# A change to a kernel

A Trainium2 kernel in raw Bass. Each change is traced through the code before it is run; then its result is given, and at the end why.

## The inputs

The reference program's inputs, by name, type and shape:

~~~text
x: float32 [16, 64, 512]
ctx_4096: float32 [16, 64, 512]
pos_BxS2: int32 [16, 64]
mask_BxSxS2_ik0: int32 [16, 64, 64]
mask_1x1xSxS2_ff0: float32 [1, 1, 64, 64]
g_xattn: float32 [2]
g_ffn: float32 [2]
L0_xattn_Wq: float32 [512, 4096]
L0_xattn_Wk: float32 [512, 1024]
L0_xattn_Wv: float32 [512, 1024]
L0_xattn_Wo: float32 [4096, 512]
L0_ffn_gate_w: float32 [16, 512]
L0_ffn_u: float32 [896, 512]
L0_ffn_g: float32 [896, 512]
L0_ffn_d: float32 [512, 896]
L1_xattn_Wq: float32 [4096, 512]
L1_xattn_Wk: float32 [1024, 512]
L1_xattn_Wv: float32 [1024, 512]
L1_xattn_Wo: float32 [512, 4096]
L1_xattn_q_norm_w: float32 [128]
L1_xattn_k_norm_w: float32 [128]
L1_ffn_A: float32 [4, 16, 512]
L1_ffn_B: float32 [4, 512, 16]
L1_ffn_Wr: float32 [4, 512]
~~~

## The kernel

This version passes the check below. Parts that the changes do not touch are left out, as marked.

~~~python
from contextlib import ExitStack
import concourse.bass as bass
import numpy as np
from concourse import mybir
P = 128
B, S, E = 16, 64, 512
T = B * S
NT = T // P
KC = E // P
H, G, D = 32, 8, 128
J = H // G
GB = 4
# ... lines 13 to 47 left out
def build(nc, x, ctx_t, pos, mask0, mask1, gate_in, wq0, wq1, wk0, wk1, wv0, wv1, wo0, wo1, up_t, rglu_t, down_t,
# ... lines 49 to 62 left out
    with stack:
# ... lines 64 to 634 left out
        def before_closing(lay, g, h):
            return isinstance(g, int) and (g, h) == (G - 1, 1)
# ... lines 637 to 649 left out
        def att_shift(eng, lay, u):
            c = att[lay]
            eng.wait_ge(*c("s_max", u + 1))
            sc = s_sb.rearrange("p (n k) -> p n k", k=QB)
            eng.tensor_tensor(sc, sc, wide(mx_c[:, :], QB), ALU.subtract).then_inc(c["s_shifted"], 1)
        def att_normalise(eng, lay, u):
            c = att[lay]
            eng.wait_ge(*c("p_rec", u + 1))
            pr = p_sb.rearrange("p (n k) -> p n k", k=QB)
            eng.tensor_tensor(pr, pr, wide(p_rec[:, :], QB), ALU.mult).then_inc(c["p_normed"], 1)
# ... lines 660 to 745 left out
        def att_pe(pe, lay, beside):
# ... lines 747 to 824 left out
            def step(g, h, do_project, do_score, do_finish, next_wq):
                us, up = 2 * g + h - 1, 2 * g + h - 2
                if before_closing(lay, g, h):
# ... lines 828 to 862 left out
                if do_score and lay:
# ... lines 864 to 871 left out
                if do_score and lay == 0:
# ... lines 873 to 929 left out
        def att_act(act, lay, beside):
# ... lines 931 to 981 left out
            def step(g, h, do_project, do_score, do_finish, next_wq):
# ... lines 983 to 1009 left out
                query_ahead = do_score and do_project and lay and h == 0 and not (isinstance(g, int) and g == 1)
                if query_ahead:
                    queries(uq, 0, 0)
                if do_score and lay:
                    norms(us)
                for j in range(J):
                    if second_first_scores(lay, g, h) and j == 2:
                        exponentials(us)
                    if j == (1 + lay if values_ahead(lay, g, h) and not before_closing(lay, g, h) else 3) and do_finish:
                        if lay == 0 and before_closing(lay, g, h):
# ... lines 1020 to 1022 left out
                        if lay and before_closing(lay, g, h):
# ... lines 1024 to 1034 left out
                if do_score and not (before_closing(lay, g, h) or second_first_scores(lay, g, h)):
# ... lines 1036 to 1044 left out
                if lay == 0 and before_closing(lay, g, h):
                    output_copy(up, 0)
                if do_score:
                    probs_high(us)
                if before_closing(lay, g, h):
# ... lines 1050 to 1068 left out
            else:
                lora_x_act(act, 0)
            for n in range(4):
                out_high(last, n)
            beside(1, -1)
            if lay:
                return
            ln_sd(act, lns[1], 0)
            for t in range(PAIRS):
                for i in LN_BESIDE[t]:
                    ln_high(act, lns[1], i)
                beside(1, t)
        def att_pool(pool, lay):
            c = att[lay]
            def wo_low(g, j):
                pool.wait_ge(*c("wo_hi", 4 * g + j + 1))
                hi, lo = wo_parts(lay, g, j)
                nc.gpsimd.tensor_tensor(lo, wo_raw[:, j, :], hi.bitcast(F32), ALU.subtract).then_inc(c["wo_lo"], 1)
            def rotate(u, h, j):
                pool.wait_ge(*c("q_read", 4 * u + j + 1))
                if isinstance(u, int) and (u, j) == (0, 0):
                    pool.wait_ge(kv["k_spilled"], 16 * KEY_SPILLS[4])
                nc.gpsimd.tensor_tensor(qT[:, h, j, :], q_t1[:, j % 2, :], q_t2[:, j % 2, :], ALU.add).then_inc(c["q_rot"], 1)
            def step(g, h, do_project, do_score, do_finish, next_wq):
                uq, us = 2 * g + h, 2 * g + h - 1
                def added(j):
                    if do_project and lay == 0:
                        rotate(uq, h, j)
                def split(wo, wq):
                    for j in wo if do_finish and h == 0 and not (isinstance(g, int) and g == 1) else ():
                        wo_low(g - 1, j)
                    for j in wq if next_wq else ():
                        att_wq_low(pool, lay, g + 1, j)
                if first_scores(lay, g, h):
                    att_shift(pool, lay, us)
                    added(0)
                    split((), (0,))
                    att_normalise(pool, lay, us)
                    added(1)
                    split((), (1,))
                    added(2)
                    split((), (2,))
                    added(3)
                    split((), (3,))
                    return
                if second_first_scores(lay, g, h):
                    for j in range(J):
                        att_wq_low(pool, lay, 1, j)
                    lora_center(pool)
                    return
                if lay and isinstance(g, int) and (g, h) == (0, 0):
                    for j in range(J):
                        wo_low(0, j)
                    return
                if lay == 0 and isinstance(g, int) and (g, h) == (1, 0):
                    added(0)
                    for j in range(J):
                        wo_low(0, j)
                    added(1)
                    att_shift(pool, lay, us)
                    added(2)
                    att_normalise(pool, lay, us)
                    added(3)
                    att_probs_low(pool, lay, us)
                    return
                if lay == 0 and before_closing(lay, g, h):
                    att_shift(pool, lay, us)
                    wo_low(G - 1, 2)
                    added(0)
                    wo_low(G - 1, 3)
                    added(1)
                    att_normalise(pool, lay, us)
                    added(2)
                    added(3)
                    return
                if before_closing(lay, g, h):
                    wo_low(G - 1, 2)
                    wo_low(G - 1, 3)
                split((0, 1), ())
                added(0)
# ... lines 1149 to 1165 stand in the diff
                    wo_low(G - 1, 0)
                    wo_low(G - 1, 1)
                if do_score and lay == 0 and not before_closing(lay, g, h):
                    att_probs_low(pool, lay, us)
            if lay:
                pool.wait_ge(*c("mask_in", 16))
            att_steps(pool, step)
            if lay:
                lora_pool(pool)
            else:
                for t in range(PAIRS - 1):
                    if t == 2:
                        pool.wait_ge(*c("s_shifted", 2 * G))
                    pool.wait_ge(*c("y_added", 4 * (2 * G - 3) + t + 1))
                    nc.gpsimd.tensor_tensor(x_sb[:, PAIRS + t, :], x_sb[:, PAIRS + t, :], wo_raw[:, t, :], ALU.add).then_inc(c["x_part"], 1)
                pool.wait_ge(*c("p_lo", 2 * G))
        def att_dve(dve, lay, beside):
            c = att[lay]
            def rotate(u, h, j):
                n = 4 * u + j
                dve.wait_ge(*c("q_done", n + 1))
                if not (isinstance(u, int) and n < 2):
                    dve.wait_ge(*c("q_rot", n - 1))
                elif n == 0:
                    dve.wait_ge(kv["k_t"], NT * NB)
                tok = slice(h * HALF, (h + 1) * HALF)
                half = D // 2
                nc.vector.tensor_tensor(q_t1[:, j % 2, :], ps_q[j % 2][:, :], cos_q[:, tok], ALU.mult).then_inc(c["q_cos"], 1)
                nc.vector.tensor_tensor(q_t2[0:half, j % 2, :], ps_q[j % 2][half:D, :], sin_q[half:D, tok], ALU.mult).then_inc(c["q_cos"], 1)
                nc.vector.tensor_tensor(q_t2[half:D, j % 2, :], ps_q[j % 2][0:half, :], sin_q[0:half, tok], ALU.mult).then_inc(c["q_read"], 1)
            def turn_scores(u, h):
                dve.wait_ge(*c("scored", u + 1))
                nc.vector.transpose(s_sb[:, :], ps_s[:, :]).then_inc(c["s_turned"], 1)
                if lay == 0 and not (isinstance(u, int) and u == 2 * G - 1):
                    att_mask(dve, lay, u, h)
            def turn_sums(u, h):
                dve.wait_ge(*c("ssq", u + 1))
                nc.vector.transpose(r_t[:, :], sums_bank(h)[:, :]).then_inc(c["ssq_t"], 1)
                if isinstance(u, int) and u == 2 * G - 1:
                    return
                dve.wait_ge(*c("ssq_t", u + 1))
                if not (isinstance(u, int) and u == 0):
                    dve.wait_ge(*c("r_ln", u))
                sums_of = r_t.rearrange("p (n q) -> p n q", q=QB)
                for k in range(4):
                    for qh in range(2):
                        src = 2 * (k // 2) + qh
                        last = nc.vector.tensor_copy(r_s[k * QB:(k + 1) * QB, qh * NQ // 2:(qh + 1) * NQ // 2],
                                                     sums_of[src * QB:(src + 1) * QB, :, 0])
                last.then_inc(c["ssq_all"], 1)
            def scale_scores(u):
                dve.wait_ge(*c("r_q", u + 1))
                dve.wait_ge(*c("s_turned", u + 1))
                sc = s_sb.rearrange("p (n a k) -> p n a k", a=2, k=QB)
                factors = r_q.rearrange("p (a n) -> p n a", a=2).unsqueeze(3).to_broadcast([P, NQ // 2, 2, QB])
                nc.vector.tensor_tensor(sc, sc, factors, ALU.mult).then_inc(c["s_scaled"], 1)
            def with_other(dst, src, op):
                for k in range(4):
                    own, other = slice(k * QB, (k + 1) * QB), slice((k ^ 1) * QB, ((k ^ 1) + 1) * QB)
                    last = nc.vector.tensor_tensor(dst[own, :], src[own, :], src[other, :], op)
                return last
            def maxima(u):
                dve.wait_ge(*c("s_masked", u + 1))
                nc.vector.tensor_reduce(mx_a[:, :], s_sb.rearrange("p (n k) -> p n k", k=QB), AX, ALU.max).then_inc(c["mx_part"], 1)
                dve.wait_ge(*c("mx_part", u + 1))
                with_other(mx_c, mx_a, ALU.max).then_inc(c["s_max"], 1)
            def sums(u):
                dve.wait_ge(*c("p_exp", u + 1))
                nc.vector.tensor_reduce(sm_a[:, :], p_sb.rearrange("p (n k) -> p n k", k=QB), AX, ALU.add).then_inc(c["sm_part"], 1)
                dve.wait_ge(*c("sm_part", u + 1))
                with_other(sm_c, sm_a, ALU.add).then_inc(c["sm_all"], 1)
                dve.wait_ge(*c("sm_all", u + 1))
                nc.vector.reciprocal(p_rec[:, :], sm_c[:, :]).then_inc(c["p_rec"], 1)
            def turn_probs(u):
                dve.wait_ge(*c("p_normed", u + 1))
                if lay == 0 and isinstance(u, int) and u == 0:
                    dve.wait_ge(kv["v_late"], LATE_SPILLS)
                nc.vector.transpose(pT[:, :], p_sb[:, :]).then_inc(c["p_turned"], 1)
            def out_low(u, n):
                half, par = divmod(n, 2)
# ... lines 1246 to 1248 left out
                                        o_hi[part].bitcast(F32), ALU.subtract).then_inc(c["o_lo"], 1)
            def add_output(u, h, t):
                n = 4 * u + t
                dve.wait_ge(*c("y_done", n + 1))
                if not (isinstance(u, int) and u == 0):
                    dve.wait_ge(*c("y_added", 4 * u if not (isinstance(u, int) and u == 2 * G - 2) else 4 * u - 4))
                i = h * PAIRS + t
                if lay == 0 and isinstance(u, int) and u == 2 * G - 1 and t < PAIRS - 1:
                    dve.wait_ge(c["x_part"], t + 1)
                nc.vector.scalar_tensor_tensor(x_sb[:, i, :], out_bank(u, t)[:, :], gates[:, lay:lay + 1], x_sb[:, i, :],
                                               ALU.mult, ALU.add).then_inc(c["y_added"], 1)
            def step(g, h, do_project, do_score, do_finish, next_wq):
                uq, us, up = 2 * g + h, 2 * g + h - 1, 2 * g + h - 2
                if before_closing(lay, g, h):
                    return
                def rotated(j):
                    if do_project and lay == 0:
                        rotate(uq, h, j)
                def end(t):
                    if do_finish:
                        add_output(up, h, t)
                if first_scores(lay, g, h):
                    turn_scores(us, 1 - h)
                    maxima(us)
                    rotated(0)
                    kv_values_lo(dve, LATE, 5)
                    sums(us)
                    rotated(1)
                    kv_values_lo(dve, LATE, 6)
                    kv_values_lo(dve, LATE, 7)
                    rotated(2)
                    rotated(3)
                    turn_probs(us)
                    return
                if second_first_scores(lay, g, h):
                    turn_sums(us, 1 - h)
                    turn_scores(us, 1 - h)
                    scale_scores(us)
                    dve.wait_ge(*c("mask_in", 16))
                    att_mask(dve, lay, us, 1 - h)
                    maxima(us)
                    att_shift(dve, lay, us)
                    sums(us)
                    att_normalise(dve, lay, us)
                    turn_probs(us)
                    turn_sums(us + 1, h)
                    att_probs_low(dve, lay, us)
                    return
                if lay == 0 and isinstance(g, int) and (g, h) == (0, 0):
                    kv_values_lo(dve, LATE, 0)
                    kv_values_lo(dve, LATE, 1)
                    rotated(0)
                    rotated(1)
                    kv_values_lo(dve, LATE, 2)
                    rotated(2)
                    rotated(3)
                    kv_values_lo(dve, LATE, 3)
                    kv_values_lo(dve, LATE, 4)
                    return
                if lay == 0 and isinstance(g, int) and (g, h) == (1, 0):
                    rotated(0)
                    att_probs_low(dve, lay, up)
                    rotated(1)
                    turn_scores(us, 1 - h)
                    out_low(up, 0)
                    out_low(up, 1)
                    maxima(us)
                    rotated(2)
                    out_low(up, 2)
                    out_low(up, 3)
                    sums(us)
                    rotated(3)
                    turn_probs(us)
                    for t in range(PAIRS):
                        end(t)
                    return
                rotated(0)
                if do_score:
                    if lay and not (isinstance(g, int) and (g, h) == (1, 0)):
                        turn_sums(us, 1 - h)
# ... lines 1329 to 1347 stand in the diff
                if do_score:
                    turn_probs(us)
                if lay == 0 and last_group(g, h):
                    turn_scores(2 * G - 2, 0)
                end(3)
                if lay == 0 and last_group(g, h):
                    maxima(2 * G - 2)
                if do_score and lay:
                    att_probs_low(dve, lay, us)
            if lay:
                dve.wait_ge(*c("qk_in", 16))
                nc.vector.tensor_tensor(qk_w[:, :], qk_in[:, 0:1], qk_in[:, 1:2], ALU.mult).then_inc(c["qk_w"], 1)
                ln_stat(dve, lns[2], NT - 1, lambda i: (moe["x_added"], i + 1))
                ln_rs(dve, lns[2], 1)
                ln_second(dve, lns[2])
            att_steps(dve, step)
            last, ln = 2 * G - 1, lns[2 * lay + 1]
            added = lambda i: c("y_added", 2 * (G - 1) * PAIRS + i + 1)
            if lay:
                turn_sums(last - 1, 0)
                turn_scores(last - 1, 0)
                scale_scores(last - 1)
            else:
                rotate(last, 1, 0)
                rotate(last, 1, 1)
                sums(last - 1)
            if lay:
                maxima(last - 1)
            out_low(last - 2, 0)
            out_low(last - 2, 1)
            if lay:
                out_low(last - 2, 2)
                out_low(last - 2, 3)
                sums(last - 1)
                add_output(last - 2, 1, 0)
                turn_sums(last, 1)
                turn_probs(last - 1)
                turn_scores(last, 1)
                scale_scores(last)
                att_probs_low(dve, lay, last - 1)
            else:
                rotate(last, 1, 2)
                rotate(last, 1, 3)
                turn_probs(last - 1)
                out_low(last - 2, 2)
                out_low(last - 2, 3)
                att_probs_low(dve, lay, last - 1)
                turn_scores(last, 1)
            att_mask(dve, lay, last, 1)
            maxima(last)
            att_shift(dve, lay, last)
            out_low(last - 1, 0)
            out_low(last - 1, 1)
            sums(last)
            out_low(last - 1, 2)
            out_low(last - 1, 3)
            att_normalise(dve, lay, last)
            turn_probs(last)
            add_output(last - 1, 0, 0)
            add_output(last - 1, 0, 1)
            att_probs_low(dve, lay, last)
            add_output(last - 2, 1, 3)
            add_output(last - 1, 0, 2)
            ln_stat(dve, ln, 0, added)
            ln_stat(dve, ln, 1, added)
            out_low(last, 0)
            out_low(last, 1)
            ln_stat(dve, ln, 2, added)
            add_output(last - 1, 0, 3)
            ln_stat(dve, ln, 3, added)
            out_low(last, 2)
            out_low(last, 3)
            if lay:
                lora_stats(dve, added)
                return
            add_output(last, 1, 0)
            ln_rs(dve, ln, 0)
            ln_norm(dve, ln, 0)
            ln_norm(dve, ln, 1)
            ln_stat(dve, ln, PAIRS, added)
# ... lines 1428 to 2011 left out
~~~

## The check

Each version is built for the chip and then run in the instruction-level simulator with its race detector on. The run must end, and the outputs must be finite and agree with the reference within bounds. A version can fail by a data race, a semaphore race, a deadlock, NaN or inf, wrong values, a read of memory that it has not written, or a refusal by the build. The simulator fills memory that was never written with NaN and refuses most reads of bytes that still belong to an earlier tile. The race detector takes semaphore waits and drains, with what follows from them, as order. Queue order serves between TensorE's matmuls and transposes, except in the row-tile case below; on another engine it does not order a compute instruction's write after an earlier compute instruction's read, whatever the distance. It also counts as data races, when nothing orders them, two engines on one PSUM bank and 32-partition quadrant, reads included; two matmuls from different row tiles of one tiling mode into one bank and quadrant; and two Pool instructions in which different Q7 cores both read or both write the same 16 partitions, the cores being counted from each operand's start partition. A wait on an engine's compute instruction covers its earlier compute instructions. Most reads of SBUF or PSUM bytes last written under another tensor's name are refused, padding included.

## Change 1, to the kernel above

~~~diff
--- before.py
+++ after.py
@@ -1149,17 +1149,21 @@
                 split((2,), (0,))
                 if do_score and lay:
                     att_mask(pool, lay, us, 1 - h)
+                if lay == 0:
+                    att_shift(pool, lay, us)
                 added(1)
                 split((3,), ())
-                if before_closing(lay, g, h) or lay == 0 and do_score:
+                if before_closing(lay, g, h):
                     att_shift(pool, lay, us)
                 added(2)
                 split((), (1,))
                 if lay and do_score and not before_closing(lay, g, h):
                     att_shift(pool, lay, us)
+                if lay == 0:
+                    att_normalise(pool, lay, us)
                 added(3)
                 split((), (2,))
-                if do_score:
+                if lay and do_score:
                     att_normalise(pool, lay, us)
                 split((), (3,))
                 if last_group(g, h):
@@ -1329,19 +1333,23 @@
                     turn_scores(us, 1 - h)
                     if lay:
                         scale_scores(us)
+                if lay == 0:
+                    maxima(us)
+                    rotated(1)
                 if do_finish:
                     out_low(up, 0)
                     out_low(up, 1)
-                rotated(1)
-                if do_score:
+                if lay and do_score:
                     maxima(us)
                 rotated(2)
                 if do_finish:
                     out_low(up, 2)
                     out_low(up, 3)
+                if lay == 0:
+                    sums(us)
                 rotated(3)
                 end(0)
-                if do_score:
+                if lay and do_score:
                     sums(us)
                 end(1)
                 end(2)
~~~

### Trace

1. The hunks, in the diff's order.
 - Pool `step`, after `split((2,), (0,))`: adds `if lay == 0: att_shift(pool, lay, us)` ahead of `added(1)`. Touches `s_sb`, `mx_c`, semaphores `s_max` (wait) and `s_shifted` (increment).
 - Pool, next guard: `if before_closing(lay, g, h) or lay == 0 and do_score:` becomes `if before_closing(lay, g, h):`.
 - Pool, ahead of `added(3)`: adds `if lay == 0: att_normalise(pool, lay, us)`. Touches `p_sb`, `p_rec`, semaphores `p_rec` and `p_normed`.
 - Pool, late normalise: `if do_score:` becomes `if lay and do_score:`.
 - DVE `step`: adds `if lay == 0: maxima(us)` and moves `rotated(1)` ahead of `out_low(up, 0)`; the old `maxima` keeps only `lay and do_score`.
 - DVE: adds `if lay == 0: sums(us)` ahead of `rotated(3)`; the old `sums` keeps only `lay and do_score`.

2. Ordinary middle step, layer 0, g = 3, h = 0: uq = 6, us = 5, up = 4. Pool runs `added(0)`, `att_shift` (waits `s_max` >= 6), `added(1)`, `added(2)`, `att_normalise` (waits `p_rec` >= 6), `added(3)`. DVE runs `rotated(0)`, `turn_scores(5)`, `maxima(5)`, `rotated(1)`, `out_low(4, 0..1)`, `rotated(2)`, `out_low(4, 2..3)`, `sums(5)`, `rotated(3)`.
 Can the two block each other? `rotate` with n = 4u + j waits `c("q_rot", n - 1)`. For j = 1, n = 25, it needs 24 rotations by Pool, all of the earlier steps. For j = 2, n = 26, it needs 25, which is `added(0)`, ahead of the shift. For j = 3, n = 27, it needs 26, which is `added(1)`; that follows `att_shift`, whose `s_max` comes from `maxima(5)`, issued by DVE before `rotated(1)`. Pool's `added(1)` needs `q_read` from `rotated(1)`, which DVE issues without needing `added(1)`. Between Pool and DVE no cycle appears.

3. Does the ACT queue close a cycle? `sums(5)` waits `p_exp`, and the exponentials need `s_shifted`. ACT's `exponentials` call for this step and the body of its loop over j are largely left out, and so is the PE order of projections and outputs. What is printed: step (1, 0) already has DVE `sums(us)` before `rotated(3)`, and Pool `att_normalise` before `added(3)`, with `rotated(1)` ahead of `out_low(up, 0)`. That is the same pattern, but the hidden lines may treat (1, 0) separately, so this point stays unsettled.

4. What replaces `do_score` in the new guards? The old lines ran `att_shift` under `lay == 0 and do_score` and `att_normalise` under `do_score`. The new ones run for every layer-0 step that reaches this part of the function. Which steps reach it on Pool?
 The early returns in Pool's `step` are: `first_scores`; `second_first_scores`; `if lay and isinstance(g, int) and (g, h) == (0, 0)`, which needs lay nonzero; `lay == 0 ... (1, 0)`; and `lay == 0 and before_closing`. Layer 0 with (0, 0) matches none of the last three. Is it perhaps `first_scores`? That branch on DVE calls `turn_scores(us, 1 - h)` and rotates with `kv_values_lo(dve, LATE, 5)`, while DVE's separate (0, 0) branch runs `LATE` 0 to 4 and no scores. With us = 2g + h - 1, the first unit us = 0 is at (0, 1). So (0, 0) falls through to the changed code on Pool. `rotate` confirms that Pool visits it: its `(u, j) == (0, 0)` test applies to uq = 0, reached through `added(0)`.

5. The trip (0, 0), layer 0, on Pool: uq = 0, us = -1. There is no unit -1 to score, and DVE's branch for this step runs no `turn_scores`, `maxima` or `sums`, then returns. The removed `do_score` was therefore what kept Pool from shifting here.
 - `added(0)`: waits `q_read` >= 1, which DVE's `rotated(0)` gives.
 - `att_shift(pool, 0, -1)`: waits `c("s_max", u + 1)`, that is a count of 0, met at once. It then reads `s_sb` and `mx_c`, writes `s_sb`, and increments `s_shifted`.
 - `added(1)`, `added(2)`.
 - `att_normalise(pool, 0, -1)`: waits `p_rec` for a count of 0, reads `p_sb` and `p_rec`, writes `p_sb`, increments `p_normed`.

6. Who has written those bytes? In the attention code `s_sb` is first written by DVE's `nc.vector.transpose(s_sb[:, :], ps_s[:, :])` in `turn_scores(0)`, at step (0, 1). `mx_c` is first written by `maxima(0)`, also at (0, 1). `p_rec` is first written by `sums(0)`; `p_sb` by the exponentials of unit 0. All these come after unit 0 is scored. Does any of them necessarily precede the Pool shift? Its wait is for zero, and of the waits before it, in `rotate`, `q_read` >= 1 covers only DVE work up to `rotated(0)` of (0, 0), which precedes `turn_scores(0)` on that queue, and `k_spilled` belongs to the key and value phase. Nothing prevents the early read.
 The allocation lines are left out. If the storage was fresh, the read meets memory never written; if it held something from the key and value phase under another tensor's name, that read is refused as well. A prior write under exactly these names is not printed.

7. The consequences later in time. `s_shifted` and `p_normed` are each one ahead from then on, so the exponentials for unit 0 and `turn_probs(0)` (which waits `p_normed` >= 1) can go before the true shift and normalise. Pool's premature write to `s_sb` also has no order against `turn_scores(0)`, whose only printed wait is `scored`. These are data races, but they need the DVE or ACT side of step (0, 1), while the bad read is in (0, 0).

8. DVE's added `maxima` and `sums` without `do_score`: (0, 0) returns earlier through its own branch, `first_scores` and (1, 0) return, `before_closing` returns. Steps that remain in layer 0 are scoring ones, so the omission does no harm there. Layer 1 keeps `lay and do_score` and, on Pool, its two guards; its `before_closing` shift also stays. That part closes.

9. Weighing. The reordering for middle steps looks sound between DVE and Pool. The certain fault is the loss of `do_score` on Pool at layer 0, (0, 0): `att_shift` with u = -1 passes a wait for zero and reads `s_sb` and `mx_c` ahead of their first writers. It is met on the first step of the layer, before the races and before any NaN could reach an output. The forecast is a read of memory never written (or holding another tensor's data), with a data race as the next most likely report.

Verdict before the run: it reads memory that it has not written, or goes out of bounds (chance of passing: 3 in 100).

### Result

The version read memory that it had not written, or went out of bounds.

~~~text
RuntimeError: Attempt to read data for sbuf tensor s_sb (id: 95) accessed memory that's potentially conflicting with
  - kw_raw1 (line 62, 
~~~

## Trying a fix

Steps 4 to 6 found it: Pool's unguarded `att_shift(pool, 0, -1)` reads `s_sb`. The message names `s_sb` against `kw_raw1` and is cut at `line 62`. Both Pool calls need `do_score`; DVE's need none, since its (0, 0) branch returns first.

~~~diff
--- before.py
+++ after.py
@@ -1150,5 +1150,5 @@
                 if do_score and lay:
                     att_mask(pool, lay, us, 1 - h)
-                if lay == 0:
+                if lay == 0 and do_score:
                     att_shift(pool, lay, us)
                 added(1)
@@ -1160,5 +1160,5 @@
                 if lay and do_score and not before_closing(lay, g, h):
                     att_shift(pool, lay, us)
-                if lay == 0:
+                if lay == 0 and do_score:
                     att_normalise(pool, lay, us)
                 added(3)
~~~

At (0, 0) Pool then only rotates, so the first shift follows `maxima(0)` and both counts match their units again. The earlier shift and normalise stay in the scoring steps. The remaining risk is a deadlock that the first fault hid: `sums` now stands before `rotated(3)`, and ACT's exponentials are in left-out lines. Steps (0, 1) and (1, 0) already run `sums` that early, which makes a pass likely. Chance of passing: 77 in 100.

The patched version passed the check.

The run confirms that restoring `do_score` to both Pool calls is enough in the simulator; the patched version was not run on a chip. The patch cures the fault and gives up nothing: the earlier shift, maxima, normalise and sums stay. The guard on `att_normalise` was not tested alone. "Pool then only rotates" rests on `next_wq`, set in left-out lines: where it is set, the `split` calls of that step also make the low parts of `wq` 0 to 3.

## Why change 1 failed

The rule that decides the case is the check's: most reads of SBUF or PSUM bytes last written under another tensor's name are refused, and Pool's read of `s_sb` in `att_shift` is one of them. Before the change `do_score` kept Pool from issuing either call for a unit that does not exist.

A chip would be harmed, likely (not run): the extra increments put `s_shifted` and `p_normed` one ahead, so `turn_probs(1)` in step (1, 0), waiting `p_normed` >= 2, could pass before unit 1 is normalised: DVE's `rotated(3)` ahead of it waits only for Pool's `added(1)`, and Pool normalises after `added(2)`.

The trace in hindsight. The forecast of the trace was right, and steps 4 to 6 decided it. Step 7 is false in two points. DVE's `rotated(3)` of (0, 0), n = 3, waits `q_rot` >= 2, that is Pool's `added(1)`, which follows the stray `att_shift`, so its write to `s_sb` is ordered before `turn_scores(0)`. DVE's `rotated(3)` of (0, 1), n = 7, waits `q_rot` >= 6, which follows Pool's `att_normalise` of unit 0, so `turn_probs(0)` cannot go before it; the count one ahead first matters to `turn_probs` at unit 1. Step 6 left open whether the storage was fresh or held another tensor; the message settles it for `s_sb`. Step 3 rested on left-out ACT and PE lines; the patched version keeps the new order and passes, so that doubt closes for the simulator.

To carry over. When a call is moved and its guard rewritten, run the first trip of the loop with the new guard: a unit index of -1 turns a wait for `u + 1` into a wait for zero, which orders nothing.
